# A change to a kernel

A Trainium2 kernel in raw Bass. Each change is traced through the code before it is run; then its result is given, and at the end why.

## The inputs

The reference program's inputs, by name, type and shape:

~~~text
L0_attn_hidden_states: float32 [4, 512, 512]
L0_attn_Wq: float32 [512, 512]
L0_attn_Wkv: float32 [512, 32]
L0_attn_Wo: float32 [512, 512]
L0_ffn_route_w: float32 [8, 512]
L0_ffn_A: float32 [8, 16, 512]
L0_ffn_Bw: float32 [8, 512, 16]
L1_attn_w_qkv: float32 [1536, 512]
L1_attn_b_qkv: float32 [1536]
L1_attn_w_out: float32 [512, 512]
L1_attn_b_out: float32 [512]
L1_ffn_W_base: float32 [512, 512]
L1_ffn_b_base: float32 [512]
L1_ffn_lora_A: float32 [16, 8, 512]
L1_ffn_lora_B: float32 [16, 512, 8]
L1_ffn_router_W: float32 [16, 512]
L1_ffn_router_b: float32 [16]
L1_ffn_domain_prior: float32 [16]
L1_ffn_active: int32 [4]
~~~

## The kernel

This version passes the check below. Parts that the changes do not touch are left out, as marked.

~~~python
from contextlib import ExitStack
import numpy as np
import concourse.bass as bass
from concourse import mybir
F32 = mybir.dt.float32
F32R = mybir.dt.float32r
BF16 = mybir.dt.bfloat16
I32 = mybir.dt.int32
U32 = mybir.dt.uint32
ALU = mybir.AluOpType
ACT = mybir.ActivationFunctionType
AX = mybir.AxisListType
P = 128
BATCH, SEQ, D = 4, 512, 512
TOKENS = BATCH * SEQ
KC = D // P
QT = SEQ // P
HEADS, HD = 32, 16
# ... lines 19 to 21 left out
EPS = 1e-5
MASKED = -1e30
SCORE_SCALE = HD ** -0.5
RSQRT_MAGIC = 1597463007.0
UH = 4
UNITS = HEADS // UH
CHUNKS = HEADS * HD // P
STACKS = 3
PART0 = 2
MAX0 = P - 2
# ... lines 32 to 70 stand in the diff
    def sb(name, shape, dt=F32, c=ctx):
        return c.enter_context(nc.sbuf_tensor(name, shape, dt))
    def ps(name, shape, dt=F32, c=ctx):
        return c.enter_context(nc.psum_tensor(name, shape, dt))
    def sem(name):
        nsem[0] += 1
        return ctx.enter_context(nc.semaphore(name))
    with ctx:
        x = sb("x", [P, TOKENS // P, D])
        xhat = sb("xhat", [P, QT, D])
        xT = sb("xT", [P, KC, SEQ])
        ident = sb("ident", [P, P])
        identb = sb("identb", [P, P], BF16)
        causal = sb("causal", [P, P], BF16)
        ln_small = (sb("ln_stats", [P, QT, 6]), sb("ln_mean", [P, QT]), sb("ln_ve", [P, QT]),
                    sb("ln_y", [P, QT]), sb("ln_a", [P, QT]))
        w_base = sb("w_base", [P, KC, D])
        w_z1 = sb("w_z1", [P, KC, Z1 + A1])
        w_b1 = sb("w_b1", [Z1, D])
        half_b = sb("half_b", [P, D])
        gate_b = sb("gate_b", [P, A1])
# ... lines 92 to 98 stand in the diff
            sem(n) for n in ("got_x0", "got_x", "got_ffn0", "got_att0", "got_raw1", "got_base1", "got_att1"))
        stored = sem("stored")
        x_rows = x_in.rearrange("b (t p) d -> p (b t) d", p=P)
# ... lines 102 to 110 left out
        with ExitStack() as c:
# ... lines 112 to 141 left out
            with nc.Block() as block:
# ... lines 143 to 189 left out
                def _(dve):
# ... lines 191 to 214 left out
                    dve.wait_ge(s_act, 1)
                    step(dve.tensor_tensor(rb[:], rb[:], lprior[:], ALU.add))
                    dve.wait_ge(consts, 5)
# ... lines 218 to 224 stand in the diff
                    for k in range(KC):
                        last = pe.matmul(pg[:, k, 0:Z1], lora_a[:, k * P:(k + 1) * P], sel_er[:].rearrange("p a r -> p (a r)"),
                                         start=True, stop=True)
                        last = pe.matmul(pg[:, k, Z1:Z1 + A1], rout[:, k * P:(k + 1) * P], sel_e16[:],
                                         start=True, stop=True)
                    last.then_inc(picked, 1)
# ... lines 231 to 233 left out
        def transposes(pe, b, pT, ready, done):
            for t in range(QT):
# ... lines 236 to 239 left out
                for k in range(KC):
                    last = pe.transpose(pT[t % 2][:, k * P:(k + 1) * P], xhat[:, t, k * P:(k + 1) * P], ident[:])
                last.then_inc(ready, 1)
        def ffn0(tag, first):
            with ExitStack() as c:
# ... lines 245 to 257 left out
                xt_ready, xt_done, h_ready, wh_done, wt_ready, wt_done, y_ready, x_done = (
                    sem(tag + n) for n in ("xt_ready", "xt_done", "h_ready", "wh_done", "wt_ready", "wt_done",
                                           "y_ready", "x_done"))
                xhat_ready, s_ln, s_gate = sem(tag + "xhat"), sem(tag + "s_ln"), sem(tag + "s_gate")
                with nc.Block() as block:
                    if first:
                        @block.gpsimd
                        def _(pool):
                            for m in Ks + Qs:
                                pool.memset(m[:].bitcast(F32), 0.0).then_inc(zeroed, 1)
                            pool.wait_ge(got_consts, 32)
                            pool.wait_ge(zeroed, 2 * STACKS)
                            pool.tensor_copy(key_rows_r[:], key_rows[:]).then_inc(rounded, 1)
# ... lines 271 to 277 stand in the diff
                                for row, at in ((0, 0), (2, MAX0)):
                                    for j in range(UH):
                                        sp.dma_start(m[at:at + 2, j, :].bitcast(F32),
                                                     key_rows_r[row:row + 2, :].bitcast(F32)).then_inc(keys_in, 16)
                            sp.wait_ge(keys_in, 2 * UH * STACKS * 16)
                    @block.tensor
                    def _(pe):
# ... lines 285 to 311 left out
                    def _(act):
                        for s in (xt_done, wt_done,):
                            act.sem_inc(s, ONE)
                        with act.Fori(0, BATCH) as b:
# ... lines 316 to 321 left out
                            for t in range(QT):
                                act.wait_ge(wt_ready, ONE + b * QT + t + 1)
                                act.wait_ge(y_ready, ONE + twice(b, t))
                                act.copy(whT[:, t % 2, :], pW[t % 2][:, 0:P]).then_inc(wt_done, 1)
                    @block.vector
                    def _(dve):
                        if first:
                            dve.wait_ge(got_x, (BATCH - 1) * 16)
                        for s in (xhat_ready, wh_done, x_done,):
                            dve.sem_inc(s, ONE)
                        with dve.Fori(0, BATCH) as b:
# ... lines 333 to 339 stand in the diff
                                logits = pH[i][:, E0 * R0:E0 * R0 + E0]
                                dve.tensor_reduce(mx[:, i:i + 1], logits, AX.X, ALU.max).then_inc(s_gate, 1)
                                dve.wait_ge(s_gate, n + 1)
                                dve.scalar_tensor_tensor(hit[:, i, :], logits, mx[:, i:i + 1], number8[:],
                                                         ALU.is_ge, ALU.mult).then_inc(s_gate, 1)
# ... lines 345 to 347 left out
                                dve.tensor_scalar(gate[:, i, :], number8[:], pick[:, i:i + 1], mx[:, i:i + 1],
                                                  ALU.is_equal, ALU.mult).then_inc(s_gate, 1)
# ... lines 350 to 364 left out
        def ffn1(tag, first, last_stage, prefetch):
            with ExitStack() as c:
# ... lines 367 to 381 left out
                xhat_ready, s_ln, s_gate, s_res = sem(tag + "xhat"), sem(tag + "s_ln"), sem(tag + "s_gate"), sem(tag + "s_res")
                with nc.Block() as block:
# ... lines 384 to 417 left out
                    def _(act):
                        for s in (xt_done, wt_done,):
                            act.sem_inc(s, ONE)
                        with act.Fori(0, BATCH) as b:
# ... lines 422 to 427 left out
                            for t in range(QT):
# ... lines 429 to 434 left out
                                act.copy(wzT[:, i, :], pW[i][0:Z1, 0:P]).then_inc(wt_done, 1)
                    @block.vector
                    def _(dve):
                        for s in (xhat_ready, wz_done, x_done,):
                            dve.sem_inc(s, ONE)
                        with dve.Fori(0, BATCH) as b:
# ... lines 441 to 447 stand in the diff
                                dve.tensor_tensor(lg[:, i, :], pZ[i][:, Z1:Z1 + A1], gate_b[:], ALU.add).then_inc(s_gate, 1)
                                dve.wait_ge(s_gate, n + 1)
                                dve.tensor_reduce(nm[:, i:i + 1], lg[:, i, :], AX.X, ALU.max, negate=True).then_inc(lg_done, 1)
                                dve.wait_ge(ex_done, b * QT + t + 1)
                                dve.reciprocal(rs[:, i:i + 1], sm[:, i:i + 1]).then_inc(s_gate, 1)
                                dve.wait_ge(s_gate, n + 2)
                                dve.tensor_scalar(al[:, i, :], ex[:, i, :], rs[:, i:i + 1], 2.0, ALU.mult, ALU.mult).then_inc(s_gate, 1)
# ... lines 455 to 460 left out
                            def residual(t):
                                dve.wait_ge(y_ready, ONE + b * QT + t + 1)
                                xt = x[:, b * QT + t, :]
# ... lines 464 to 481 left out
        def attention(tag, w_q, w_k, w_v, w_o, own_k, got_weights, n_weights, b_qk, b_v, b_o):
            GROUPS = [(0, (0, 1, 2, 3)), (1, (0, 1)), (1, (2, 3))] + [(qt, (j,)) for qt in (2, 3) for j in range(UH)]
# ... lines 484 to 488 left out
            items = [("T", t) for t in range(QT)]
            if not own_k:
                items += [("K", 0)]
            items += projected(0) + [("V", t) for t in (range(QT) if own_k else (0,))] + projected(1)
            items += groups(0, 0, len(GROUPS)) + [("M", 0)] + groups(1, 0, HALF)
            for n in range(UNITS):
                if n % 2 == 0 and n // 2 + 2 < CHUNKS:
# ... lines 496 to 509 stand in the diff
                if own_k:
                    vv = sb(tag + "vv", [P, QT, HEADS, HD, 2], F32, c)
                else:
                    k_all = Ks[0][:, 0, :]
# ... lines 514 to 538 stand in the diff
                def item_ready(eng, b, item):
                    eng.wait_ge(ready, b * N + at[item] + 1)
# ... lines 541 to 548 stand in the diff
                    elif at[item] == 0:
                        pe.wait_ge(bank_read, ONE + b * ND)
                def stack_free(eng, b, n):
                    eng.wait_ge(s_ready, ONE + b * UNITS * PAIRS + max(n - STACKS + 1, 0) * PAIRS)
                def stack_loaded(eng, b, n):
                    eng.wait_ge(loaded[n % STACKS], (b * uses[n % STACKS] + n // STACKS + 1) * LOADS * 16)
                def keys(n, j, rows, cols):
                    return Ks[n % STACKS][0:rows, j, cols] if own_k else k_all[0:rows, cols]
                def part(kind, i):
                    return parts[:, i + (2 if kind == "K" else 0), :]
                with nc.Block() as block:
                    @block.tensor
                    def _(pe):
# ... lines 562 to 564 left out
                        with pe.Fori(0, BATCH) as b:
                            def project(kind, c, weights, cols):
                                item = (kind, c)
                                bank_free(pe, b, item)
                                m = weights[:, 0, cols].shape[-1]
                                for k in range(KC):
                                    last = pe.matmul(psum_of(item)[0:m, :], weights[:, k, cols], xT[:, k, :],
                                                     start=(k == 0), stop=(k == KC - 1))
                                last.then_inc(ready, 1)
# ... lines 574 to 577 left out
                            def max_scores(n, lo, hi):
                                for g in range(lo, hi):
                                    if g == 0:
# ... lines 581 to 587 stand in the diff
                                    width = (qt + 1) * P
                                    for i, j in enumerate(heads):
                                        pe.matmul(out_bank[:, i * width:(i + 1) * width],
                                                  Qs[n % STACKS][0:MAX0, j, qt * P:(qt + 1) * P],
                                                  keys(n, j, MAX0, slice(0, width)), start=True, stop=False)
                                        last = pe.matmul(out_bank[:, (i + 1) * width - P:(i + 1) * width],
# ... lines 594 to 608 stand in the diff
                                    for j in range(2):
                                        pe.matmul(pS[p][:, j, 0:SEQ - kt * P],
                                                  keys(n, 2 * p + j, P, slice(kt * P, (kt + 1) * P)),
                                                  Qs[n % STACKS][:, 2 * p + j, kt * P:SEQ], start=True, stop=False)
                                        last = pe.matmul(pS[p][:, j, 0:P], identb[:], causal_t[:], start=False, stop=True)
                                    last.then_inc(s_ready, 1)
                            def values(n, kt):
                                pe.wait_ge(exp_done, ONE + b * UNITS * PAIRS + n * PAIRS + kt * 2 + 2)
                                if kt == 0:
                                    pe.wait_ge(o_done, ONE + b * UNITS + n)
                                for j in range(UH):
                                    v_tile = (vv[:, kt, n * UH + j] if own_k else vv[:, kt]).rearrange("p d s -> p (d s)")
                                    last = pe.matmul(pO[32 * j:32 * (j + 1), kt * P:SEQ], v_tile,
# ... lines 622 to 654 left out
                            for n in range(UNITS):
# ... lines 656 to 669 left out
                                if n + 2 < UNITS:
                                    max_scores(n + 2, 0, 3)
                                values(n, 2)
# ... lines 673 to 685 stand in the diff
                            act.sem_inc(s, ONE)
                        with act.Fori(0, BATCH) as b:
                            def high(kind, c):
                                item_ready(act, b, (kind, c))
                                if not own_k and kind == "K":
# ... lines 691 to 697 stand in the diff
                                    col = c + (CHUNKS if kind == "K" else 0)
                                    act.activation(dst, psum_of((kind, c))[:], ACT.Identity,
                                                   bias=b_qk[:, col:col + 1]).then_inc(hi_done, 1)
                            def high_chunk(c):
# ... lines 702 to 711 stand in the diff
                                    act.wait_ge(s_ready, ONE + b * UNITS * PAIRS + n * PAIRS + kt * 2 + p + 1)
                                    act.activation(probs[kt % 2][:, 2 * p:2 * p + 2, 0:SEQ - kt * P],
                                                   pS[p][:, :, 0:SEQ - kt * P], ACT.Exp, scale=SCORE_SCALE).then_inc(exp_done, 1)
                            for t in range(QT):
                                item_ready(act, b, ("T", t))
                                act.copy(xT[:, :, t * P:(t + 1) * P],
                                         psum_of(("T", t))[:].rearrange("p (k q) -> p k q", k=KC)).then_inc(xt_done, 1)
                            if not own_k:
# ... lines 720 to 726 stand in the diff
                                    high_chunk(n // 2 + 2)
# ... lines 728 to 734 stand in the diff
                                act.copy(o_raw[:, n % 2, :], pO[:]).then_inc(o_done, 1)
                    @block.gpsimd
# ... lines 737 to 754 stand in the diff
                                dve.wait_ge(hi_done, b * NS + split_at[(kind, c)] + 1)
                                src = psum_of((kind, c))
                                if not own_k and kind == "K":
                                    rows = k_first[2 * HD:3 * HD, 0, :]
                                    dve.tensor_tensor(rows, src[2 * HD:3 * HD, :], rows.bitcast(F32), ALU.subtract).then_inc(bank_read, 1)
                                    return
                                hi, lo = part(kind, 0), part(kind, 1)
                                if b_qk is None:
                                    dve.tensor_tensor(lo, src[:], hi.bitcast(F32),
                                                      ALU.subtract).then_inc(bank_read, 1)
# ... lines 765 to 772 left out
                            def maxima(n, lo, hi):
                                for g in range(lo, hi):
                                    item_ready(dve, b, ("A", n, g))
                                    qt, heads = GROUPS[g]
                                    width, m = (qt + 1) * P, len(heads)
# ... lines 778 to 792 stand in the diff
                            low_chunk(0)
                            if own_k:
                                for t in range(QT):
                                    item_ready(dve, b, ("V", t))
                                    dve.tensor_tensor(vv[:, t, :, :, 0], psum_of(("V", t))[:].rearrange("p (h d) -> p h d", h=HEADS),
                                                      b_v[:].rearrange("p (h d) -> p h d", h=HEADS), ALU.add).then_inc(bank_read, 1)
                            else:
                                item_ready(dve, b, ("V", 0))
# ... lines 801 to 868 stand in the diff
                                             k_first[:, 0, :].bitcast(F32)).then_inc(key_parts_in, 16)
                            store_parts(0)
# ... lines 871 to 875 left out
                            for n in range(UNITS):
                                if n % 2 == 0 and n // 2 + 2 < CHUNKS:
# ... lines 878 to 886 stand in the diff
            attention("m_", w_q0, w_k0, w_v0, w_o0, False, got_att0, 4, None, None, None)
        layer0a.close()
# ... lines 889 to 891 left out
        if stages < 4:
            with nc.Block() as block:
                @block.sync
                def _(sp):
# ... lines 896 to 918 left out
def kernel(stages=6, **inputs):
# ... lines 920 to 928 left out
    slopes = (4.0 * 2.0 ** (-0.25 * _np.arange(1, HEADS + 1))).astype(_np.float32)
    hi = (slopes.view(_np.uint32) & _np.uint32(0xFFFFF000)).view(_np.float32)
    pos = _np.arange(SEQ, dtype=_np.float32)
    laid = {
# ... lines 933 to 947 left out
        "lora_a": g["L1_ffn_lora_A"].reshape(E1 * R1, D),
        "lora_b": g["L1_ffn_lora_B"].transpose(0, 2, 1).reshape(E1 * R1, D),
        "router_w": g["L1_ffn_router_W"],
# ... lines 951 to 957 stand in the diff
    arrays, aps = {}, {}
    for name, a in laid.items():
        a = _np.ascontiguousarray(a)
# ... lines 961 to 966 left out
~~~

## The check

Each version is built for the chip and then run in the instruction-level simulator with its race detector on. The run must end, and the outputs must be finite and agree with the reference within bounds. A version can fail by a data race, a semaphore race, a deadlock, NaN or inf, wrong values, a read of memory that it has not written, or a refusal by the build. The simulator fills memory that was never written with NaN and refuses most reads of bytes that still belong to an earlier tile.

## Change 1, to the kernel above

~~~diff
--- before.py
+++ after.py
@@ -32,39 +32,51 @@
 ONE, DMA_ONE = 1, 16
 def twice(b, t):
     return b * QT + max(t - 1, 0)
-def layer_norm(dve, x, xhat, small, nb, sem, base, xhat_free, ready):
-    stats, mean, ve, y, a = small
-    n = QT
-    for t in range(QT):
-        dve.bn_stats(stats[:, t, :], x[:, nb * QT + t, :]).then_inc(sem, 1)
-    dve.wait_ge(sem, base + n)
-    dve.tensor_tensor(mean[:], stats[:, :, 1], stats[:, :, 4], ALU.add).then_inc(sem, 1)
-    dve.tensor_tensor(a[:], stats[:, :, 1], stats[:, :, 4], ALU.subtract).then_inc(sem, 1)
-    dve.tensor_tensor(ve[:], stats[:, :, 2], stats[:, :, 5], ALU.add).then_inc(sem, 1)
-    dve.wait_ge(sem, base + n + 3)
-    dve.tensor_scalar(mean[:], mean[:], 0.5, None, ALU.mult).then_inc(sem, 1)
-    dve.tensor_tensor(a[:], a[:], a[:], ALU.mult).then_inc(sem, 1)
-    dve.tensor_scalar(ve[:], ve[:], 1.0 / D, EPS, ALU.mult, ALU.add).then_inc(sem, 1)
-    dve.wait_ge(sem, base + n + 6)
-    dve.scalar_tensor_tensor(ve[:], a[:], 0.25, ve[:], ALU.mult, ALU.add).then_inc(sem, 1)
-    n += 7
-    dve.wait_ge(sem, base + n)
-    dve.tensor_scalar(y[:].bitcast(I32), ve[:].bitcast(I32), -0.5, RSQRT_MAGIC, ALU.mult, ALU.add).then_inc(sem, 1)
-    n += 1
-    for _ in range(3):
+class LayerNorm:
+    STEPS = QT + 7 + 1 + 9
+    def __init__(self, dve, x, xhat, small, nb, sem, base):
+        self.dve, self.x, self.xhat, self.nb, self.sem, self.base = dve, x, xhat, nb, sem, base
+        self.stats, self.mean, self.var, self.y, self.a = small
+    def statistics(self, t):
+        self.dve.bn_stats(self.stats[:, t, :], self.x[:, self.nb * QT + t, :]).then_inc(self.sem, 1)
+    def scales(self):
+        dve, sem, base, stats = self.dve, self.sem, self.base, self.stats
+        mean, var, y, a = self.mean, self.var, self.y, self.a
+        n = QT
         dve.wait_ge(sem, base + n)
-        dve.tensor_tensor(a[:], y[:], y[:], ALU.mult).then_inc(sem, 1)
-        dve.wait_ge(sem, base + n + 1)
-        dve.scalar_tensor_tensor(a[:], a[:], -0.5, ve[:], ALU.mult, ALU.mult).then_inc(sem, 1)
-        dve.wait_ge(sem, base + n + 2)
-        dve.scalar_tensor_tensor(y[:], a[:], 1.5, y[:], ALU.add, ALU.mult).then_inc(sem, 1)
-        n += 3
-    dve.wait_ge(sem, base + n)
-    xhat_free()
-    for t in range(QT):
-        dve.tensor_scalar(xhat[:, t, :], x[:, nb * QT + t, :], mean[:, t:t + 1], y[:, t:t + 1],
-                          ALU.subtract, ALU.mult).then_inc(ready, 1)
-LN_STEPS = QT + 7 + 1 + 9
+        dve.tensor_tensor(mean[:], stats[:, :, 1], stats[:, :, 4], ALU.add).then_inc(sem, 1)
+        dve.tensor_tensor(a[:], stats[:, :, 1], stats[:, :, 4], ALU.subtract).then_inc(sem, 1)
+        dve.tensor_tensor(var[:], stats[:, :, 2], stats[:, :, 5], ALU.add).then_inc(sem, 1)
+        dve.wait_ge(sem, base + n + 3)
+        dve.tensor_scalar(mean[:], mean[:], 0.5, None, ALU.mult).then_inc(sem, 1)
+        dve.tensor_tensor(a[:], a[:], a[:], ALU.mult).then_inc(sem, 1)
+        dve.tensor_scalar(var[:], var[:], 1.0 / D, EPS, ALU.mult, ALU.add).then_inc(sem, 1)
+        dve.wait_ge(sem, base + n + 6)
+        dve.scalar_tensor_tensor(var[:], a[:], 0.25, var[:], ALU.mult, ALU.add).then_inc(sem, 1)
+        n += 7
+        dve.wait_ge(sem, base + n)
+        dve.tensor_scalar(y[:].bitcast(I32), var[:].bitcast(I32), -0.5, RSQRT_MAGIC, ALU.mult, ALU.add).then_inc(sem, 1)
+        n += 1
+        for _ in range(3):
+            dve.wait_ge(sem, base + n)
+            dve.tensor_tensor(a[:], y[:], y[:], ALU.mult).then_inc(sem, 1)
+            dve.wait_ge(sem, base + n + 1)
+            dve.scalar_tensor_tensor(a[:], a[:], -0.5, var[:], ALU.mult, ALU.mult).then_inc(sem, 1)
+            dve.wait_ge(sem, base + n + 2)
+            dve.scalar_tensor_tensor(y[:], a[:], 1.5, y[:], ALU.add, ALU.mult).then_inc(sem, 1)
+            n += 3
+        assert n == self.STEPS
+        dve.wait_ge(sem, base + n)
+    def rows(self, t, ready):
+        self.dve.tensor_scalar(self.xhat[:, t, :], self.x[:, self.nb * QT + t, :], self.mean[:, t:t + 1],
+                               self.y[:, t:t + 1], ALU.subtract, ALU.mult).then_inc(ready, 1)
+    def whole(self, xhat_free, ready):
+        for t in range(QT):
+            self.statistics(t)
+        self.scales()
+        xhat_free()
+        for t in range(QT):
+            self.rows(t, ready)
 def macaron(nc, x_in, w, out, stages=6):
     ctx = ExitStack()
     nsem = [0]
@@ -92,7 +104,7 @@
         causal_t = sb("causal_t", [P, P], BF16)
         Qs = [sb(f"Qs{i}", [P, UH, SEQ], F32R) for i in range(STACKS)]
         Ks = [sb(f"Ks{i}", [P, UH, SEQ], F32R) for i in range(STACKS)]
-        slopes = sb("slopes", [2, HEADS])
+        spread_q = nc.dram_tensor("spread_q", (CHUNKS, 2 + 2 * HD, P // HD, SEQ), F32, kind="Internal").ap()
         got_consts, zeroed, rounded, keys_in, passed = (
             sem(n) for n in ("got_consts", "zeroed_stacks", "rounded", "keys_in", "passed"))
         got_x0, got_x, got_ffn0, got_att0, got_raw1, got_base1, got_att1 = (
@@ -218,7 +230,7 @@
                     step(dve.tensor_scalar(bias_bc[:], ones16[:], rb[:, 0:1], None, ALU.mult))
                     step(dve.tensor_scalar(half_b[:], half_b[:], 0.5, None, ALU.mult))
                     dve.wait_ge(got_x0, QT * 16)
-                    layer_norm(dve, x, xhat, ln_small, 0, s_ln, 0, lambda: None, xhat_ready)
+                    LayerNorm(dve, x, xhat, ln_small, 0, s_ln, 0).whole(lambda: None, xhat_ready)
                 @block.tensor
                 def _(pe):
                     pe.wait_ge(s_dve, 17)
@@ -271,7 +283,7 @@
                         @block.sync
                         def _(sp):
                             sp.dma_start(key_rows[:], w["key_rows"]).then_inc(got_consts, 16)
-                            sp.dma_start(slopes[:], w["slopes"]).then_inc(got_consts, 16)
+                            sp.dma_start(spread_q[:, 0:2, :, :], w["slopes"]).then_inc(got_consts, 16)
                             sp.wait_ge(zeroed, 2 * STACKS)
                             sp.wait_ge(rounded, 1)
                             for m in Ks:
@@ -333,7 +345,7 @@
                             def xhat_free():
                                 dve.wait_ge(xt_ready, (b + 1) * QT)
                             dve.wait_ge(x_done, ONE + b * QT)
-                            layer_norm(dve, x, xhat, ln_small, (b + 1) % BATCH, s_ln, b * LN_STEPS, xhat_free, xhat_ready)
+                            LayerNorm(dve, x, xhat, ln_small, (b + 1) % BATCH, s_ln, b * LayerNorm.STEPS).whole(xhat_free, xhat_ready)
                             def route(t):
                                 i, n = t % 2, b * QT * 4 + t * 4
                                 dve.wait_ge(h_ready, ONE + b * QT + t + 1)
@@ -441,7 +453,7 @@
                             def xhat_free():
                                 dve.wait_ge(xt_ready, (b + 1) * QT)
                             dve.wait_ge(x_done, ONE + b * QT)
-                            layer_norm(dve, x, xhat, ln_small, (b + 1) % BATCH, s_ln, b * LN_STEPS, xhat_free, xhat_ready)
+                            LayerNorm(dve, x, xhat, ln_small, (b + 1) % BATCH, s_ln, b * LayerNorm.STEPS).whole(xhat_free, xhat_ready)
                             def gate(t):
                                 i, n = t % 2, b * QT * 3 + t * 3
                                 dve.wait_ge(z_ready, b * QT + t + 1)
@@ -496,14 +508,16 @@
                     items += projected(n // 2 + 2)
                 if n + 1 < UNITS:
                     items += groups(n + 1, HALF, len(GROUPS)) + [("M", n + 1)] + groups(n + 2, 0, HALF)
-            items += [("W", t) for t in range(QT)]
             at = {item: i for i, item in enumerate(items)}
-            N, ND = len(items), len(items) - QT
-            splits = [item for item in items if item[0] in "QKM"]
+            by_dve = [item for item in items if item[0] not in "TM"]
+            dve_at = {item: i for i, item in enumerate(by_dve)}
+            N, ND = len(items), len(by_dve)
+            splits = [item for item in items if item[0] in "QK"]
             split_at = {item: i for i, item in enumerate(splits)}
             NS = len(splits)
             LOADS = 4 if own_k else 2
             PARTS = 4 if own_k else 2
+            SPREADS = PARTS // 2
             PAIRS = QT * UH // 2
             uses = [len(range(s, UNITS, STACKS)) for s in range(STACKS)]
             with ExitStack() as c:
@@ -514,25 +528,30 @@
                     k_first = sb(tag + "k_first", [3 * HD, 1, SEQ], F32R, c)
                     vv = sb(tag + "vv", [P, QT, HD, 2], F32, c)
                 parts = sb(tag + "parts", [P, PARTS, SEQ], F32R, c)
-                spread = nc.dram_tensor(tag + "spread", (CHUNKS, PARTS, P, SEQ), F32, kind="Internal").ap()
+                if own_k:
+                    spread_k = nc.dram_tensor(tag + "spread_k", (CHUNKS, 2 * HD, P // HD, SEQ), F32, kind="Internal").ap()
                 probs = [sb(f"{tag}probs{i}", [P, UH, SEQ - i * P], F32, c) for i in range(2)]
                 o_raw = sb(tag + "o_raw", [P, 2, SEQ], F32, c)
                 oT = sb(tag + "oT", [P, CHUNKS, SEQ], F32, c)
                 den = sb(tag + "den", [P, SEQ], F32, c)
+                sums = sb(tag + "sums", [P, 2, SEQ // HD], F32, c)
+                inv_dram = nc.dram_tensor(tag + "inv", (CHUNKS, P // HD, SEQ), F32, kind="Internal").ap()
                 neg_max = sb(tag + "neg_max", [P, QT, UH], F32, c)
-                nm_hi = sb(tag + "nm_hi", [UH, SEQ], F32R, c)
-                nm_lo = sb(tag + "nm_lo", [UH, SEQ], F32R, c)
+                nm_parts = sb(tag + "nm_parts", [P, QT, 2, UH], F32R, c)
+                nm_rows = sb(tag + "nm_rows", [2 * UH, SEQ], F32R, c)
                 bank = [ps(f"{tag}bank{i}", [P, 512], F32, c) for i in range(3)]
                 pS = [ps(f"{tag}pS{i}", [P, 2, 512], F32, c) for i in range(2)]
                 pO = ps(tag + "pO", [P, 512], F32, c)
                 ready, xt_done, bank_read, hi_done = (sem(tag + n) for n in ("ready", "xt_done", "bank_read", "hi_done"))
-                s_ready, exp_done, pv_done, o_done, ones_in = (
-                    sem(tag + n) for n in ("s_ready", "exp_done", "pv_done", "o_done", "ones_in"))
+                s_ready, exp_done, pv_done, o_done, ones_in, max_split, s_split, max_rows_out, w_ready, x_done = (
+                    sem(tag + n) for n in ("s_ready", "exp_done", "pv_done", "o_done", "ones_in", "max_split", "s_split",
+                                           "max_rows_out", "w_ready", "x_done"))
                 spread_out = sem(tag + "spread_out")
                 loaded = [sem(f"{tag}loaded{i}") for i in range(STACKS)]
                 max_in = sem(tag + "max_in")
                 packed = [sem(f"{tag}packed{i}") for i in range(2)]
-                slopes_in, norm_done, s_den, s_res = (sem(tag + n) for n in ("slopes_in", "norm_done", "s_den", "s_res"))
+                inverted, inv_out, inv_in, norm_done, s_res = (
+                    sem(tag + n) for n in ("inverted", "inv_out", "inv_in", "norm_done", "s_res"))
                 xhat_ready, s_ln, key_parts_in = sem(tag + "xhat"), sem(tag + "s_ln"), sem(tag + "key_parts_in")
                 def psum_of(item):
                     return bank[at[item] % 3]
@@ -541,8 +560,10 @@
                 def item_read(eng, b, item):
                     if item[0] == "T":
                         eng.wait_ge(xt_done, b * QT + item[1] + 1)
+                    elif item[0] == "M":
+                        eng.wait_ge(max_rows_out, b * UNITS + item[1] + 1)
                     else:
-                        eng.wait_ge(bank_read, ONE + b * ND + at[item] - QT + 1)
+                        eng.wait_ge(bank_read, ONE + b * ND + dve_at[item] + 1)
                 def bank_free(pe, b, item):
                     if at[item] >= 3:
                         item_read(pe, b, items[at[item] - 3])
@@ -581,7 +602,6 @@
                                         if not own_k and n == 0:
                                             pe.wait_ge(key_parts_in, (b + 1) * 16)
                                         stack_loaded(pe, b, n)
-                                        pe.wait_ge(slopes_in, b * UNITS + n + 1)
                                     bank_free(pe, b, ("A", n, g))
                                     out_bank = psum_of(("A", n, g))
                                     qt, heads = GROUPS[g]
@@ -594,15 +614,17 @@
                                                          identb[:], causal[:], start=False, stop=True)
                                     last.then_inc(ready, 1)
                             def max_rows(n):
-                                item_read(pe, b, ("A", n, len(GROUPS) - 1))
+                                pe.wait_ge(max_split, ONE + b * UNITS + n + 1)
                                 bank_free(pe, b, ("M", n))
                                 for qt in range(QT):
-                                    last = pe.transpose(psum_of(("M", n))[0:UH, qt * P:(qt + 1) * P],
-                                                        neg_max[:, qt, :], ident[:])
+                                    last = pe.transpose(psum_of(("M", n))[0:2 * UH, qt * P:(qt + 1) * P],
+                                                        nm_parts[:, qt].rearrange("p i h -> p (i h)").bitcast(F32), ident[:])
                                 last.then_inc(ready, 1)
                             def scores(n, kt):
                                 if kt == 0:
-                                    pe.wait_ge(max_in, DMA_ONE + (b * UNITS + n + 1) * 32)
+                                    pe.wait_ge(max_in, DMA_ONE + (b * UNITS + n + 1) * 16)
+                                    if n == 0:
+                                        pe.wait_ge(x_done, ONE + b * QT)
                                 for p in range(2):
                                     i = n * PAIRS + kt * 2 + p
                                     pe.wait_ge(exp_done, ONE + b * UNITS * PAIRS + max(i - 1, 0))
@@ -673,13 +695,16 @@
                                 if n + 2 < UNITS:
                                     max_scores(n + 2, 3, HALF)
                                 values(n, 3)
+                            pe.wait_ge(exp_done, ONE + (b + 1) * UNITS * PAIRS)
+                            pe.wait_ge(norm_done, ONE + b * CHUNKS + CHUNKS - 1)
+                            for t in range(QT):
+                                for k in range(CHUNKS - 1):
+                                    pe.matmul(pS[t // 2][:, t % 2, :], oT[:, k, t * P:(t + 1) * P], w_o[:, k, :],
+                                              start=(k == 0), stop=False)
                             pe.wait_ge(norm_done, ONE + (b + 1) * CHUNKS)
                             for t in range(QT):
-                                bank_free(pe, b, ("W", t))
-                                for k in range(CHUNKS):
-                                    last = pe.matmul(psum_of(("W", t))[:], oT[:, k, t * P:(t + 1) * P], w_o[:, k, :],
-                                                     start=(k == 0), stop=(k == CHUNKS - 1))
-                                last.then_inc(ready, 1)
+                                pe.matmul(pS[t // 2][:, t % 2, :], oT[:, CHUNKS - 1, t * P:(t + 1) * P],
+                                          w_o[:, CHUNKS - 1, :], start=False, stop=True).then_inc(w_ready, 1)
                     @block.scalar
                     def _(act):
                         for s in (exp_done, o_done,):
@@ -691,7 +716,7 @@
                                     act.copy(k_first[:, 0, :], psum_of((kind, c))[0:3 * HD, :]).then_inc(hi_done, 1)
                                     return
                                 dst = part(kind, 0)
-                                act.wait_ge(spread_out, DMA_ONE + (b * CHUNKS + c) * 16)
+                                act.wait_ge(spread_out, DMA_ONE + (b * CHUNKS + c) * SPREADS * 16)
                                 if b_qk is None:
                                     act.copy(dst, psum_of((kind, c))[:]).then_inc(hi_done, 1)
                                 else:
@@ -702,10 +727,10 @@
                                 high("Q", c)
                                 if own_k:
                                     high("K", c)
-                            def high_max(n):
-                                act.wait_ge(max_in, DMA_ONE + (b * UNITS + n) * 32)
+                            def copy_max(n):
+                                act.wait_ge(max_in, DMA_ONE + (b * UNITS + n) * 16)
                                 item_ready(act, b, ("M", n))
-                                act.copy(nm_hi[:], psum_of(("M", n))[0:UH, :]).then_inc(hi_done, 1)
+                                act.copy(nm_rows[:], psum_of(("M", n))[0:2 * UH, :]).then_inc(max_rows_out, 1)
                             def exps(n, kt):
                                 for p in range(2):
                                     act.wait_ge(pv_done, ONE + b * UNITS * QT + max(n * QT + kt - 1, 0))
@@ -720,7 +745,7 @@
                                 high("K", 0)
                             high_chunk(0)
                             high_chunk(1)
-                            high_max(0)
+                            copy_max(0)
                             for n in range(UNITS):
                                 exps(n, 0)
                                 if n % 2 == 0 and n // 2 + 2 < CHUNKS:
@@ -728,7 +753,7 @@
                                 exps(n, 1)
                                 exps(n, 2)
                                 if n + 1 < UNITS:
-                                    high_max(n + 1)
+                                    copy_max(n + 1)
                                 exps(n, 3)
                                 act.wait_ge(packed[n % 2], DMA_ONE + (b * CHUNKS + n // 2) * 32)
                                 act.wait_ge(pv_done, ONE + b * UNITS * QT + (n + 1) * QT)
@@ -737,18 +762,10 @@
                     def _(pool):
                         for t in range(QT):
                             pool.memset(vv[:, t, :, :, 1] if own_k else vv[:, t, :, 1], 1.0).then_inc(ones_in, 1)
-                        pool.wait_ge(ones_in, QT)
-                        with pool.Fori(0, BATCH) as b:
-                            for n in range(UNITS):
-                                stack_free(pool, b, n)
-                                pool.sem_inc(passed, 1)
-                                pool.tensor_copy(Qs[n % STACKS][0:2, :, :],
-                                                 slopes[:, n * UH:(n + 1) * UH].unsqueeze(2).broadcast_to([2, UH, SEQ])
-                                                 ).then_inc(slopes_in, 1)
                     @block.vector
                     def _(dve):
                         dve.wait_ge(ones_in, QT)
-                        for s in (xhat_ready, bank_read, norm_done,):
+                        for s in (xhat_ready, bank_read, norm_done, max_split, x_done, inverted,):
                             dve.sem_inc(s, ONE)
                         with dve.Fori(0, BATCH) as b:
                             def low(kind, c):
@@ -778,15 +795,18 @@
                                     dve.tensor_reduce(neg_max[:, qt, heads[0]:heads[0] + m],
                                                       psum_of(("A", n, g))[:, 0:m * width].rearrange("p (h k) -> p h k", h=m),
                                                       AX.X, ALU.max, negate=True).then_inc(bank_read, 1)
-                            def low_max(n):
-                                dve.wait_ge(hi_done, b * NS + split_at[("M", n)] + 1)
-                                dve.tensor_tensor(nm_lo[:], psum_of(("M", n))[0:UH, :],
-                                                  nm_hi[:].bitcast(F32), ALU.subtract).then_inc(bank_read, 1)
-                            def normalise(c):
+                            def split_max(n):
+                                item_read(dve, b, ("A", n, len(GROUPS) - 1))
+                                hi, lo = nm_parts[:, :, 0, :], nm_parts[:, :, 1, :]
+                                dve.tensor_copy(hi, neg_max[:]).then_inc(s_split, 1)
+                                dve.wait_ge(s_split, b * UNITS + n + 1)
+                                dve.tensor_tensor(lo, neg_max[:], hi.bitcast(F32), ALU.subtract).then_inc(max_split, 1)
+                            def invert_sums(c):
                                 for s in range(2):
                                     dve.wait_ge(packed[s], DMA_ONE + (b * CHUNKS + c + 1) * 32)
-                                dve.reciprocal(den[:], den[:]).then_inc(s_den, 1)
-                                dve.wait_ge(s_den, b * CHUNKS + c + 1)
+                                dve.reciprocal(sums[:, c % 2, :], sums[:, c % 2, :]).then_inc(inverted, 1)
+                            def normalise(c):
+                                dve.wait_ge(inv_in, (b * CHUNKS + c + 1) * 16)
                                 dve.tensor_tensor(oT[:, c, :], oT[:, c, :], den[:], ALU.mult).then_inc(norm_done, 1)
                             if not own_k:
                                 low("K", 0)
@@ -801,68 +821,83 @@
                                 dve.tensor_copy(vv[:, :, :, 0], psum_of(("V", 0))[:, 0:QT * HD].rearrange("p (t d) -> p t d", t=QT)
                                                 ).then_inc(bank_read, 1)
                             low_chunk(1)
-                            def xhat_free():
-                                item_ready(dve, b, ("T", QT - 1))
-                            dve.wait_ge(bank_read, ONE + b * ND)
-                            layer_norm(dve, x, xhat, ln_small, (b + 1) % BATCH, s_ln, b * LN_STEPS, xhat_free, xhat_ready)
+                            dve.wait_ge(x_done, ONE + b * QT)
+                            norm = LayerNorm(dve, x, xhat, ln_small, (b + 1) % BATCH, s_ln, b * LayerNorm.STEPS)
                             maxima(0, 0, len(GROUPS))
-                            low_max(0)
+                            split_max(0)
                             maxima(1, 0, HALF)
                             for n in range(UNITS):
                                 if n % 2 == 0 and n // 2 + 2 < CHUNKS:
                                     low_chunk(n // 2 + 2)
                                 if n + 1 < UNITS:
                                     maxima(n + 1, HALF, len(GROUPS))
-                                    low_max(n + 1)
+                                    split_max(n + 1)
+                                if n % 2 == 0 and n >= 2:
+                                    invert_sums(n // 2 - 1)
                                 if n + 2 < UNITS:
                                     maxima(n + 2, 0, HALF)
-                                if n % 2 == 0 and n >= 2:
-                                    normalise(n // 2 - 1)
+                                if n < QT:
+                                    norm.statistics(n)
+                                elif n == QT:
+                                    norm.scales()
+                                elif n == QT + 1:
+                                    item_ready(dve, b, ("T", QT - 1))
+                                    for t in range(QT):
+                                        norm.rows(t, xhat_ready)
+                                if n % 2 == 1 and n >= 3:
+                                    normalise((n - 3) // 2)
+                            invert_sums(CHUNKS - 1)
                             normalise(CHUNKS - 1)
                             for t in range(QT):
-                                item_ready(dve, b, ("W", t))
-                                xt = x[:, b * QT + t, :]
+                                dve.wait_ge(w_ready, b * QT + t + 1)
+                                xt, y = x[:, b * QT + t, :], pS[t // 2][:, t % 2, :]
                                 if b_o is None:
-                                    dve.tensor_tensor(xt, psum_of(("W", t))[:], xt, ALU.add).then_inc(bank_read, 1)
+                                    dve.tensor_tensor(xt, y, xt, ALU.add).then_inc(x_done, 1)
                                 else:
-                                    dve.tensor_tensor(xt, psum_of(("W", t))[:], xt, ALU.add).then_inc(s_res, 1)
+                                    dve.tensor_tensor(xt, y, xt, ALU.add).then_inc(s_res, 1)
                                     dve.wait_ge(s_res, b * QT + t + 1)
-                                    dve.tensor_tensor(xt, xt, b_o[:], ALU.add).then_inc(bank_read, 1)
+                                    dve.tensor_tensor(xt, xt, b_o[:], ALU.add).then_inc(x_done, 1)
                     @block.sync
                     def _(sp):
-                        for s in (spread_out, max_in, packed[0], packed[1],):
+                        for s in (spread_out, max_in, packed[0], packed[1], inv_out,):
                             sp.sem_inc(s, DMA_ONE)
                         with sp.Fori(0, BATCH) as b:
                             def store_parts(c):
                                 item_read(sp, b, ("K", c) if own_k else ("Q", c))
-                                sp.dma_start(spread[c].rearrange("i p t -> p i t"),
-                                             parts[:].bitcast(F32)).then_inc(spread_out, 16)
+                                for i, dram in enumerate((spread_q[c, 2:, :, :], spread_k[c]) if own_k else (spread_q[c, 2:, :, :],)):
+                                    sp.dma_start(dram.rearrange("(i d) h t -> (d h) i t", i=2),
+                                                 parts[:, 2 * i:2 * i + 2, :].bitcast(F32)).then_inc(spread_out, 16)
                             def load_stack(n):
                                 c, first = n // 2, (n % 2) * UH
-                                sp.wait_ge(spread_out, DMA_ONE + (b * CHUNKS + c + 1) * 16)
+                                sp.wait_ge(spread_out, DMA_ONE + (b * CHUNKS + c + 1) * SPREADS * 16)
                                 sp.sem_inc(passed, 1)
                                 stack_free(sp, b, n)
-                                rows = spread[c].rearrange("i (d h) t -> (i d) h t", d=HD)[:, first:first + UH, :]
-                                def load(stack, at, lo, hi):
-                                    sp.dma_start(stack[n % STACKS][PART0 + at * HD:PART0 + (at + hi - lo) * HD, :, :].bitcast(F32),
-                                                 rows[lo * HD:hi * HD]).then_inc(loaded[n % STACKS], 16)
-                                load(Qs, 0, 0, 2)
-                                load(Qs, 2, 0, 1)
+                                def load(stack, dram, at, lo, hi):
+                                    sp.dma_start(stack[n % STACKS][at:at + hi - lo, :, :].bitcast(F32),
+                                                 dram[c, lo:hi, first:first + UH, :]).then_inc(loaded[n % STACKS], 16)
+                                load(Qs, spread_q, 0, 0, 2 + 2 * HD)
+                                load(Qs, spread_q, 2 + 2 * HD, 2, 2 + HD)
                                 if own_k:
-                                    load(Ks, 0, 2, 3)
-                                    load(Ks, 1, 2, 4)
+                                    load(Ks, spread_k, PART0, 0, HD)
+                                    load(Ks, spread_k, PART0 + HD, 0, 2 * HD)
                             def load_max(n):
                                 item_read(sp, b, ("M", n))
-                                for i, part in enumerate((nm_hi, nm_lo)):
-                                    sp.dma_start(Qs[n % STACKS][MAX0 + i:MAX0 + i + 1, :, :].bitcast(F32),
-                                                 part[:].bitcast(F32)).then_inc(max_in, 16)
+                                sp.dma_start(Qs[n % STACKS][MAX0:MAX0 + 2, :, :].bitcast(F32),
+                                             nm_rows[:].bitcast(F32)).then_inc(max_in, 16)
                             def pack(n):
                                 c, r = n // 2, (n % 2) * UH * HD
                                 sp.wait_ge(o_done, ONE + b * UNITS + n + 1)
+                                sp.dma_start(oT[r:r + UH * HD, c, :], o_raw[0:P:2, n % 2, :]).then_inc(packed[n % 2], 16)
+                                if n % 2 == 0:
+                                    sp.wait_ge(inv_out, DMA_ONE + (b * CHUNKS + max(c - 1, 0)) * 16)
+                                sp.dma_start(sums[r:r + UH * HD, c % 2, :], o_raw[1:P:2 * HD, n % 2, :]).then_inc(packed[n % 2], 16)
+                            def spread_sums(c):
+                                sp.wait_ge(inverted, ONE + b * CHUNKS + c + 1)
+                                sp.dma_start(inv_dram[c].rearrange("h (d q) -> (h d) q", d=HD), sums[:, c % 2, :]).then_inc(inv_out, 16)
+                                sp.wait_ge(inv_out, DMA_ONE + (b * CHUNKS + c + 1) * 16)
                                 sp.sem_inc(passed, 1)
                                 sp.wait_ge(norm_done, ONE + b * CHUNKS + c)
-                                for i, dst in enumerate((oT[r:r + UH * HD, c, :], den[r:r + UH * HD, :])):
-                                    sp.dma_start(dst, o_raw[i:P:2, n % 2, :]).then_inc(packed[n % 2], 16)
+                                sp.dma_start(den[:], inv_dram[c].unsqueeze(1).broadcast_to([P // HD, HD, SEQ])).then_inc(inv_in, 16)
                             if not own_k:
                                 item_read(sp, b, ("K", 0))
                                 sp.dma_start(k_all[PART0:PART0 + 3 * HD, :].bitcast(F32),
@@ -878,9 +913,12 @@
                                     store_parts(n // 2 + 2)
                                 if n + 1 < UNITS:
                                     load_max(n + 1)
+                                if n % 2 == 1 and n >= 3:
+                                    spread_sums((n - 3) // 2)
                                 if n + STACKS < UNITS:
                                     load_stack(n + STACKS)
                                 pack(n)
+                            spread_sums(CHUNKS - 1)
         if stages >= 1:
             ffn0("a_", True)
         if stages >= 2:
@@ -951,7 +989,7 @@
         "router_b": g["L1_ffn_router_b"],
         "prior": g["L1_ffn_domain_prior"],
         "active": g["L1_ffn_active"],
-        "slopes": _np.stack([hi, slopes - hi]),
+        "slopes": _np.ascontiguousarray(_np.broadcast_to(_np.stack([hi, slopes - hi]).reshape(2, CHUNKS, P // HD, 1).swapaxes(0, 1), (CHUNKS, 2, P // HD, SEQ))),
         "key_rows": _np.stack([pos, pos, pos * 0 + 1, pos * 0 + 1]),
     }
     nc = _bacc.Bacc("TRN2", target_bir_lowering=False, num_devices=1)
~~~

### Trace

1. Hunks, in order.
 - `layer_norm` becomes class `LayerNorm` (`statistics`, `scales`, `rows`, `whole`); same small tiles and semaphore.
 - SBUF `slopes` becomes DRAM `spread_q` (4, 34, 8, 512).
 - The prologue, ffn0 and ffn1 call `.whole`; ffn0's slopes DMA now writes `spread_q[:, 0:2]`.
 - Items: W leaves the list; `by_dve`, `dve_at`, new `ND`; M leaves `splits`; `SPREADS`.
 - Tiles: `spread_k`, `sums`, `inv_dram`, `nm_parts`, `nm_rows`; several semaphores.
 - `item_read` gets an M case; PE drops `slopes_in`; `max_rows` transposes 8 columns; `scores` waits on `x_done`; W matmuls use `pS`.
 - ACT: `copy_max`. Pool: slopes loop removed. DVE: `split_max`, `invert_sums`, spread-out LayerNorm, residual from `pS`. SP: new stores, loads, `pack`, `spread_sums`.
 - Host: `slopes` laid out as (4, 2, 8, 512).

2. LayerNorm count. `scales` begins at n = 4, then +7, +1 and 3×3, giving 21; `STEPS = QT + 7 + 1 + 9` is 21, so the assert holds. The increments are 4 + 3 + 3 + 1 + 1 + 9 = 21. In attention, statistics run at n = 0..3, scales at 4, rows at 5, and each dependent step keeps its wait. Rows overwrite `xhat` after `item_ready(dve, b, ("T", QT - 1))`, the last PE reader. Statistics of batch 3 read x[0], whose residual is covered by `dve.wait_ge(x_done, ONE + b * QT)`.

3. Slopes rows. Does anything write Qs rows 0:2 before PE reads them? `load(Qs, spread_q, 0, 0, 2 + 2 * HD)` brings DRAM rows 0..33: slopes, Q hi, Q lo. `load(Qs, spread_q, 34, 2, 18)` repeats Q hi in rows 34..49. The old layout was slopes 0:2, hi and lo 2:34, hi 34:50: equal. Head c*8 + first + j equals n*4 + j, the old slice. For own_k, Ks rows 2:18 take hi and 18:50 take hi, lo, as before. Four loads against `LOADS = 4`, two against 2, so `stack_loaded` covers what `slopes_in` covered; `stack_free` is waited on by SP before these loads. The slopes DMA into DRAM counts in `got_consts`, on which Pool waits for 32 before `rounded`, and SP waits on `rounded`.

4. Rounding lost? The removed Pool copy rounded to F32R. `hi` is masked with 0xFFFFF000, leaving 12 significant bits, and `slopes - hi` holds at most the low 12 bits; both are short values, and the split was built for this format. The destination was and is written through `.bitcast(F32)` by DMA elsewhere. No numeric change of weight follows.

5. `store_parts`. DRAM [32, 8, 512] viewed `"(i d) h t -> (d h) i t"`: d steps 4096 = 8×512, so (d h) merges to 128 partitions; partition d*8 + h matches the old `"i (d h) t"`. With own_k two DMAs post to `spread_out`; thresholds carry `SPREADS`. Can chunk c+1's increments fill chunk c's wait? ACT's `high` waits for chunk c's full count before rewriting `parts`, and the next store follows that through `bank_read`, so no mixing. `spread_k` is named only under own_k.

6. Item counters. DVE's `bank_read` order is lows, V, lows, A groups, which is `items` without T and M. Residuals no longer post there, and `ND = len(by_dve)` agrees. `hi_done` is posted only for Q and K, matching `NS`. The last item of a batch is M7, which ACT reads; the next batch's item 0 waits only on `bank_read`. Could PE overwrite M7's bank early? `scores(7, 0)` waited for `max_in` of unit 7, whose DMA followed `max_rows_out`, so PE is already behind that read.

7. Maxima split. `hi` copy, wait `s_split`, then `lo`; both land in `nm_parts`, and `max_split` rises after an in-order DVE. PE waits `ONE + b*8 + n + 1`, preset by DVE's list. The transpose takes [128, 8] fp32 to 8 partitions by 128; rows are i*4 + h. `nm_rows` [8, 512] into Qs[126:128, 4, 512] is i then h: right order. The shapes differ, as the passing [4, 512] into [1, 4, 512] copy already did, with equal element counts.
 Is `neg_max` or `nm_parts` overwritten too early? The next maxima waits on an A item that PE issues after M(n), and M(n) waited on `max_split(n)`. `split_max(n+1)` likewise follows an A item issued after M(n), so the transposes have finished. The Trainium skill's TensorE page says matmuls start and complete in program order, which this relies on.

8. `nm_rows` reuse: `copy_max(n)` waits `16 + (b*8+n)*16`, one DMA per unit, and `load_max(n+1)` cannot be issued before it, so the count is unambiguous.

9. Denominators. pO rows are 32j + 2d + s, so sums sit at 1, 33, 65, 97: `o_raw[1:P:2 * HD]`. 4×512 = 64×32 elements, so sums row r + 16h + d holds block d of head h. The store `"h (d q) -> (h d) q"` with q = 32 puts them back as [8, 512]; broadcasting over 16 gives den row 16h + d, the row of `oT`. Both packs fill all 128 rows before the reciprocal, which waits on both `packed` counts.

10. Reuse of `sums`. Pack 4 (c = 2) waits inv_out ≥ 16 + (4b+1)*16, chunk 0's store; pack 6 waits for chunk 1's; c = 0 and 1 wait for all of the last batch. SP presets `inv_out` with 16. Each store is waited out, so its increments do not overlap another's. `den` is refilled only after `norm_done ≥ ONE + 4b + c`, its last reader. `inv_dram` is read only after `inv_out`; its former den read is proved complete by normalise and a later `norm_done` wait on SP.

11. Deadlock? DVE n = 2 `invert_sums(0)` needs packs 0 and 1, issued at SP n = 0, 1. SP n = 3 `spread_sums(0)` needs that; before it `load_max(4)` needs `split_max(4)`, which DVE n = 3 issues ahead of `normalise(0)`. `maxima(5, 0, HALF)` needs `load_stack(5)`, from SP n = 2. DVE n = 4 needs pack 3, which follows `spread_sums(0)` without needing normalise(0). At the end: inverted(2) at DVE n = 6, `spread_sums(2)` at SP n = 7, then pack 7, `invert_sums(3)`, `spread_sums(3)` after normalise(2). No cycle in the printed order; some PE loop lines are left out.

12. Output product in `pS`. `exp_done ≥ ONE + (b+1)*64` frees it. Each [t//2][:, t%2] is 2 KiB, one bank, so four open groups lie in four banks; the Trainium skill's PSUM page says `first_mm` clears only the bank written, and only inside the quadrants it covers. Partial sums of k = 0..2 survive until k = 3. Banks total 3 + 4 + 1 = 8. DVE reads bank t after `w_ready` t+1 while PE writes others. In the next batch `scores(0, 0)` waits `x_done ≥ ONE + 4b` before touching pS. With `b_o`, `x_done` rises after the bias add.
 `oT` of the next batch is packed after `o_done`, itself behind PE's earlier W matmuls.

13. Space falls per partition: `nm_hi`, `nm_lo` and `slopes` release 4224 bytes, while `nm_rows`, `nm_parts` and `sums` add 2432. Pool's lost `ones_in` wait guarded its own loop only; DVE keeps `dve.wait_ge(ones_in, QT)`.

14. Forecast: no fault found. The riskiest new access is the reuse of `pS` for the output product across batches; `pe.wait_ge(x_done, ONE + b * QT)` closes it. Residual doubt lies in left-out PE lines and in reshaping DMAs at build. A pass is expected.

Verdict before the run: it passes the check (chance of passing: 84 in 100).

### Result

The version passed the check.

## Why change 1 passed

A near version deadlocked:

~~~text
DeadlockException: Deadlock detected!
simulate(): machine quiescent with 7 timeline(s) still parked — deadlock:
  Core 0: SP waits for an instruction of its own.
  The program has branches, so an instruction said to be still to come may never run.
  Core 0: SP is stuck at I-3461 (DMACopy, kernel.py:893): m_inv_out (Sem154) is 16 and must be >= 32. SP I-3467 (DMACopy, kernel.py:896) would add 16, but comes 3 instructions after this wait, on the same engine; 3 more instructions would add to it.
[cut]
~~~

From that version to this one (the hunks that bear on the fault; one other is left out):

~~~diff
--- before.py
+++ after.py
@@ -535,5 +535,5 @@
                 oT = sb(tag + "oT", [P, CHUNKS, SEQ], F32, c)
                 den = sb(tag + "den", [P, SEQ], F32, c)
-                sums = sb(tag + "sums", [P, SEQ // HD], F32, c)
+                sums = sb(tag + "sums", [P, 2, SEQ // HD], F32, c)
                 inv_dram = nc.dram_tensor(tag + "inv", (CHUNKS, P // HD, SEQ), F32, kind="Internal").ap()
                 neg_max = sb(tag + "neg_max", [P, QT, UH], F32, c)
@@ -805,5 +805,5 @@
                                 for s in range(2):
                                     dve.wait_ge(packed[s], DMA_ONE + (b * CHUNKS + c + 1) * 32)
-                                dve.reciprocal(sums[:], sums[:]).then_inc(inverted, 1)
+                                dve.reciprocal(sums[:, c % 2, :], sums[:, c % 2, :]).then_inc(inverted, 1)
                             def normalise(c):
                                 dve.wait_ge(inv_in, (b * CHUNKS + c + 1) * 16)
@@ -890,9 +890,9 @@
                                 sp.dma_start(oT[r:r + UH * HD, c, :], o_raw[0:P:2, n % 2, :]).then_inc(packed[n % 2], 16)
                                 if n % 2 == 0:
-                                    sp.wait_ge(inv_out, DMA_ONE + (b * CHUNKS + c) * 16)
-                                sp.dma_start(sums[r:r + UH * HD, :], o_raw[1:P:2 * HD, n % 2, :]).then_inc(packed[n % 2], 16)
+                                    sp.wait_ge(inv_out, DMA_ONE + (b * CHUNKS + max(c - 1, 0)) * 16)
+                                sp.dma_start(sums[r:r + UH * HD, c % 2, :], o_raw[1:P:2 * HD, n % 2, :]).then_inc(packed[n % 2], 16)
                             def spread_sums(c):
                                 sp.wait_ge(inverted, ONE + b * CHUNKS + c + 1)
-                                sp.dma_start(inv_dram[c].rearrange("h (d q) -> (h d) q", d=HD), sums[:]).then_inc(inv_out, 16)
+                                sp.dma_start(inv_dram[c].rearrange("h (d q) -> (h d) q", d=HD), sums[:, c % 2, :]).then_inc(inv_out, 16)
                                 sp.wait_ge(inv_out, DMA_ONE + (b * CHUNKS + c + 1) * 16)
                                 sp.sem_inc(passed, 1)
~~~

The place most easily broken is `pack` on SP, which refills `sums` while the store that frees it, `spread_sums`, is issued by the same in-order queue. `spread_sums((n - 3) // 2)` runs at odd n ≥ 3, so chunk 0's store is issued at n = 3, after `pack(2)`, which starts chunk 1.

With one `sums` buffer, `pack(2)` waited for `inv_out` ≥ 16 + 1*16 = 32, meaning chunk 0's store. SP had only its preset of 16, and the store stood behind the wait. The message reports this: `m_inv_out` is 16 and must be >= 32, and the adding DMACopy I-3467 comes later on SP. Counted from the hunk header, line 893 is the `sums` DMA in `pack` and line 896 the store in `spread_sums`; a bound of 32 belongs to c = 1 of batch 0, which is `pack(2)`.

The passing version gives `sums` two slots and waits for `max(c - 1, 0)` stores. In batch 0, c = 1 needs 16, already preset. `pack(4)` (c = 2) needs 32, supplied by `spread_sums(0)` at n = 3. `pack(6)` (c = 3) needs 48, supplied by `spread_sums(1)` at n = 5. Slot c % 2 is thus refilled only after the store of chunk c - 2. The deciding rule, from the code and the message, is that a queue cannot wait for its own later instruction.

The trace in hindsight. The forecast was right. Step 10 decided it: `Pack 4 (c = 2) waits inv_out ≥ 16 + (4b+1)*16` is chunk 0's store, and pack 6 waits for chunk 1's. It did not place those stores on SP ahead of the packs. Step 11 gives `spread_sums(0)` at SP n = 3 but never tests pack's own `inv_out` wait against it, and this is the loop on which the near version hung. The final step named `pS` as the riskiest place instead.

Steps 7 and 11 rest partly on left-out PE loop lines. The pass settles the doubts about those lines and about the reshaping DMAs for the simulator; a chip run was not run.

To carry over. When a DMA queue both refills a buffer and issues the store that frees it, list that queue's instructions by loop trip and check that each refill's wait asks only for stores issued earlier; a store that is issued after the next chunk's first refill needs a further slot.
